# Gated cross-attention, channel mixing, multi-head attention and top-2 mixture-of-experts layers

A Trainium2 kernel in raw Bass, and a series of changes to it. Each change is traced through the code, then its result is given.

The first phase walks the batch in pairs: each of the `IT` turns works on buffers `u` = 0 and 1, the tensor engine fills PSUM banks `tb`, `mb` and `ring`, the scalar and vector engines read them, and the Pool engine works in SBUF and issues the scatters. Each token's row, with its destination number and weight, is scattered by indirect DMA into `slots_dram`, grouped by expert and padded to tiles of 128. The second phase runs `TILES` = 39 tiles alternately through two buffers: `load_slots`, `take_in`, `hidden`, `glu` with `gate`, and `send`, which scatters weighted rows into `hidden_dram`. A last phase adds the two expert rows of each token, projects them and stores the output. Counting semaphores, most begun at `START` = 1 by the engine that raises them, order the steps.

## The inputs

The reference program's inputs, by name, type and shape:

~~~text
x: float32 [8, 256, 256]
ctx_1024: float32 [8, 77, 256]
g_xattn: float32 [2]
g_ffn: float32 [2]
L0_ffn_W_r: float32 [256, 256]
L0_ffn_W_k: float32 [256, 256]
L0_ffn_W_v: float32 [256, 256]
L0_ffn_mu_r: float32 [256]
L0_ffn_mu_k: float32 [256]
L1_xattn_w_q: float32 [256, 256]
L1_xattn_b_q: float32 [256]
L1_xattn_w_kv: float32 [256, 512]
L1_xattn_b_kv: float32 [512]
L1_xattn_w_out: float32 [256, 256]
L1_xattn_b_out: float32 [256]
L1_ffn_Wg: float32 [8, 256]
L1_ffn_W1: float32 [8, 1024, 256]
L1_ffn_b1: float32 [8, 1024]
L1_ffn_Wo: float32 [256, 512]
L1_ffn_bo: float32 [256]
~~~

## The kernel

This version passes the check below. Parts that the changes do not touch are left out, as marked.

~~~python
from contextlib import ExitStack
import numpy as np
import concourse.bass as bass
from concourse import mybir
from concourse.alu_op_type import AluOpType as ALU
F32 = mybir.dt.float32
BF16 = mybir.dt.bfloat16
U32 = mybir.dt.uint32
I32 = mybir.dt.int32
ACT = mybir.ActivationFunctionType
AX_X = mybir.AxisListType.X
P = 128
B, T, D = 8, 256, 256
KT = D // P
TT = T // P
C = 77
H, HD = 16, 16
HB = P // HD
E, TOPK = 8, 2
F = 512
FT = F // P
IT = B // 2
EPS = 1e-5
CAP = B * T + P
TILES = (B * T * TOPK + E * (P - 1)) // P
IDLE = TILES - B * T * TOPK // P
SLOTS = E * CAP + IDLE * P
ROW = D + 16
QT = 4
START = 1
VEC_STEPS = 82
def start(eng, *sems, value=START):
    for s in sems:
        for one in s if isinstance(s, list) else [s]:
            eng.sem_inc(one, value)
class Steps:
    def __init__(self, eng, sem, base):
        self.eng, self.sem, self.base, self.n = eng, sem, base, 0
    def done(self, instruction):
        self.n += 1
        instruction.then_inc(self.sem, 1)
    def wait(self):
        self.eng.wait_ge(self.sem, self.base + self.n)
def build(nc, d, out):
    with ExitStack() as ctx:
        def sb(name, shape, dt=F32):
            return ctx.enter_context(nc.sbuf_tensor(name, shape, dt))
        def sem(name):
            return ctx.enter_context(nc.semaphore(name))
        def pair(make, name, *a):
            return [make(f"{name}{u}", *a) for u in range(2)]
# ... lines 52 to 67 left out
        iotas = sb("iotas", [P, 2, E])
        tile_no = sb("tile_no", [1, TILES + 1])
        half_power = sb("half_power", [P, TT])
        zeros = sb("zeros", [P, ROW])
        numbers = sb("numbers", [P, 2 * TT + 1])
        carrier = sb("carrier", [P, 9])
        table_in = sb("table_in", [P, 1])
        x = pair(sb, "x", [P, TT, D])
        z = pair(sb, "z", [P, TT, D])
        stats = pair(sb, "stats", [P, TT, 6])
        mv = pair(sb, "mv", [P, TT, 2])
        vare = pair(sb, "vare", [P, TT])
        rstd = pair(sb, "rstd", [P, TT])
# ... lines 81 to 154 left out
        bank = [ctx.enter_context(nc.psum_tensor(f"bank{i}", [P, 512], F32)) for i in range(8)]
        tb, mb, ring = bank[0:2], bank[2:4], bank[4:8]
        slots_dram = nc.dram_tensor("slots_dram", (SLOTS, ROW), F32, kind="Internal").ap()
        hidden_dram = nc.dram_tensor("hidden_dram", (TOPK * B * T + P, F), F32, kind="Internal").ap()
# ... lines 159 to 179 left out
            pair(sem, n) for n in ("var3_ready", "rstd3_ready", "z3_ready", "z3T_ps", "aT3_ready"))
        lg_ps, dl_ready, el_ready, oh_ready, rank_ps, slot_ready = (
            pair(sem, n) for n in ("lg_ps", "dl_ready", "el_ready", "oh_ready", "rank_ps", "slot_ready"))
        rank_taken = pair(sem, "rank_taken")
        sent_first, sent, z3_free, meta_put = (pair(sem, n) for n in ("sent_first", "sent", "z3_free", "meta_put"))
        vec_step = sem("vec_step")
        tab_step, tab_ready, pad_done = sem("tab_step"), sem("tab_ready"), sem("pad_done")
        sl_in, slT_ps, slT_ready, hh_ps, gate_ready, sig_ready, gh_ready = (
            pair(sem, n) for n in ("sl_in", "slT_ps", "slT_ready", "hh_ps", "gate_ready", "sig_ready", "gh_ready"))
        val_ready = pair(sem, "val_ready")
        number_ready, g_sent, g_free = (pair(sem, n) for n in ("number_ready", "g_sent", "g_free"))
        got_in = [sem(f"got_in{q}") for q in range(QT)]
        sum_ready, sumT_ps, sumT_ready, out4_ps, y_ready = (
            sem(n) for n in ("sum_ready", "sumT_ps", "sumT_ready", "out4_ps", "y_ready"))
        y_out_done = pair(sem, "y_out_done")
        s_init = sem("s_init")
        block = ctx.enter_context(nc.Block())
        def m_tok(u):
            return mb[u][:, :].rearrange("p (t d) -> p t d", t=TT)
        def t_chan(u):
            return tb[u][:, :].rearrange("p (k t) -> p k t", k=KT)
        def flat(a):
            return a.rearrange("p a b -> p (a b)")
        @block.sync
        def _(sp):
            def load_x(n, u):
                sp.dma_start(x[u][:, :, :], d["x"][bass.ds(n, 1), :, :].rearrange(
                    "n (t p) d -> p (n t) d", p=P)).then_inc(x_in[u], 16)
            def load_context(n, u):
                sp.dma_start(cxT[u][:, :, :], d["ctxT"][bass.ds(n, 1), :, :].rearrange(
                    "n (k p) c -> p (n k) c", p=P)).then_inc(cx_in[u], 16)
                sp.dma_start(cx[u][:, :], d["ctx"][bass.ds(n, 1), :, :].rearrange(
                    "n c d -> (n c) d")).then_inc(cx_in[u], 16)
            def load_expert(e):
                sp.dma_start(w_1[:, bass.ds(e, 1), :, :].rearrange("p e k f -> p (e k) f"),
                             d["w_1"][bass.ds(e, 1), :, :].rearrange("e (k p) f -> p (e k) f", p=P)).then_inc(s_w1, 16)
            start(sp, x_in, cx_in, sl_in, got_in, y_out_done)
            for u in range(2):
                load_x(u, u)
            for u in range(2):
                load_context(u, u)
            for t, n in ((rows, "rows"), (headmask, "headmask"), (w_g, "w_g"), (ident16, "ident16"),
                         (negsel16, "negsel"), (tri_ones16, "tri_ones"), (iotas, "iotas"), (tile_no, "tile_no"),
                         (numbers, "numbers")):
                sp.dma_start(t[:], d[n]).then_inc(s_small, 16)
            with sp.Fori(0, IT - 1) as i:
                for u in range(2):
                    sp.wait_ge(x2_done[u], START + i + 1)
# ... lines 228 to 236 left out
            for u in range(2):
                sp.wait_ge(xk_ready[u], START + IT)
                sp.wait_ge(o_ps[u], START + IT)
            sp.dma_start(b_1[:, 0:E // 2, :], d["b_1"][:, 0:E // 2, :]).then_inc(s_b1, 16)
            sp.wait_ge(pv_done, START + 16 * IT)
            sp.dma_start(b_1[:, E // 2:E, :], d["b_1"][:, E // 2:E, :]).then_inc(s_b1, 16)
            sp.wait_ge(s_init, 10)
            sp.wait_ge(tab_ready, 1)
            for e in range(E):
                at = sp.value_load(fill_i[0:1, e:e + 1], min_val=0, max_val=E * CAP - P)
                sp.dma_start(slots_dram[bass.ds(at, P), :], zeros[:, :]).then_inc(pad_done, 16)
            sp.wait_ge(pad_done, 16 * E)
            sp.wait_ge(s_idle, 16 * IDLE)
            for u in range(2):
                sp.wait_ge(sent_first[u], 16 * TT * IT)
                sp.wait_ge(sent[u], 16 * TT * IT)
            def load_slots(j, i, u):
                row = sp.value_load(tile_r[0:1, bass.ds(j, 1)], min_val=0, max_val=SLOTS - P)
                sp.wait_ge(slT_ps[u], START + i)
                sp.wait_ge(number_ready[u], START + i)
                sp.dma_start(sl[u], slots_dram[bass.ds(row, P), :]).then_inc(sl_in[u], 16)
            with sp.Fori(0, TILES // 2) as i:
                for u in range(2):
                    load_slots(2 * i + u, i, u)
            load_slots(TILES - 1, TILES // 2, 0)
            def load_hidden(i, q):
                sp.wait_ge(sum_ready, QT * i + q + 1)
                sp.dma_start(got[q], hidden_dram[0:TOPK * B * T, :].rearrange(
                    "(i q p k) f -> q i p (k f)", q=QT, p=P, k=TOPK)[q, bass.ds(i, 1), :, :].rearrange(
                    "i p f -> p (i f)")).then_inc(got_in[q], 16)
            def store(i, u):
                sp.wait_ge(y_ready, QT * i + TT * (u + 1) + QT)
                sp.dma_start(out.rearrange("(i u) (t p) d -> u i p t d", u=2, p=P)[u, bass.ds(i, 1), :, :, :].rearrange(
                    "i p t d -> p (i t) d"),
                             y_out[u][:, :, :]).then_inc(y_out_done[u], 16)
            sp.wait_ge(g_sent[0], 16 * (TILES // 2 + 1))
            sp.wait_ge(g_sent[1], 16 * (TILES // 2))
            sp.wait_ge(gh_ready[0], START + TILES // 2 + 1)
            sp.wait_ge(gh_ready[1], START + TILES // 2)
            for q in range(QT):
                load_hidden(0, q)
            with sp.Fori(0, IT - 1) as i:
# ... lines 279 to 287 left out
        def _(pool):
            start(pool, rstd_ready, kbd_ready, kbd16_ready, rstd3_ready, z3_free, meta_put, number_ready, g_free)
            pool.memset(half_power[:, :], -0.5).then_inc(s_init, 1)
            for u in range(2):
                pool.memset(aTs[u][:, :, 0:1], 0.0).then_inc(s_init, 1)
                pool.memset(v[u][:, :, HD:HD + 1], 1.0).then_inc(s_init, 1)
            pool.memset(ones_row[:, :], 1.0).then_inc(s_init, 1)
            pool.memset(zeros[:, :], 0.0).then_inc(s_init, 1)
            for u in range(2):
                pool.memset(z3[u][:, :, D:ROW], 0.0).then_inc(s_init, 1)
            pool.wait_ge(s_init, 9)
            def inverse_deviation(i, k):
                for u in range(2):
# ... lines 301 to 303 left out
            def keys(i):
                for dst, ready, used in ((kbd16, kbd16_ready, s_ps), (kbd, kbd_ready, st_ps)):
                    for u in range(2):
                        pool.wait_ge(kT_ready[u], START + i + 1)
                        pool.wait_ge(used, START + 16 * i)
                        for k in range(KT):
                            pool.tensor_tensor(
                                dst[u][:, k * HB:(k + 1) * HB, :],
                                kT[u][:, k, :].unsqueeze(1).to_broadcast([P, HB, C]),
                                headmask[:, :].unsqueeze(2).to_broadcast([P, HB, C]), ALU.mult).then_inc(ready[u], 1)
            def turn(i, more):
                if more:
                    inverse_deviation(i + 1, 0)
                for u in range(2):
                    pool.wait_ge(var3_ready[u], START + i + 1)
                    pool.tensor_tensor(rstd3[u][:, :], vare3[u][:, :], half_power[:, :], ALU.pow)\
                        .then_inc(rstd3_ready[u], 1)
                if more:
                    inverse_deviation(i + 1, 1)
                    keys(i + 1)
                    inverse_deviation(i + 1, 2)
                for k, counts in enumerate((sent_first, sent)):
                    for u in range(2):
                        if k == 0:
                            pool.wait_ge(slot_ready[u], START + i + 1)
                        else:
                            pool.wait_ge(sent_first[u], 16 * TT * (i + 1))
                        pool.tensor_tensor(z3[u][:, :, D:D + 2], meta[:, k, TT * u:TT * (u + 1), :],
                                           zeros[:, 0:2 * TT].rearrange("p (t c) -> p t c", t=TT), ALU.add)\
                            .then_inc(meta_put[u], 1)
                        pool.wait_ge(meta_put[u], START + TOPK * i + k + 1)
                        pool.tensor_tensor(carrier[:, 3 + u:4 + u], zeros[:, 0:1], zeros[:, 0:1], ALU.add)
                        for t in range(TT):
                            c = k * TT + t
                            pool.indirect_dma_start(
                                out=slots_dram, out_offset=bass.IndirectOffsetOnAxis(ap=slot[u][:, c:c + 1], axis=0),
                                in_=z3[u][:, t, :], in_offset=None).then_inc(counts[u], 16)
                for u in range(2):
                    pool.wait_ge(sent[u], 16 * TT * (i + 1))
                    pool.tensor_tensor(carrier[:, 7 + u:8 + u], zeros[:, 0:1], zeros[:, 0:1], ALU.add)\
                        .then_inc(z3_free[u], 1)
# ... lines 345 to 348 left out
            inverse_deviation(0, 2)
            pool.tensor_copy(zeros[:, D:D + 1], numbers[:, 2 * TT:2 * TT + 1]).then_inc(s_init, 1)
            pool.wait_ge(s_init, 10)
            for i in range(IDLE):
                pool.dma_start(slots_dram[E * CAP + i * P:E * CAP + (i + 1) * P, :],
                               zeros[:, :]).then_inc(s_idle, 16)
            with pool.Fori(0, IT - 1) as i:
                turn(i, True)
            turn(IT - 1, False)
            def free(i, u):
                pool.wait_ge(g_sent[u], 16 * (i + 1))
                pool.tensor_tensor(carrier[:, 1 + u:2 + u], zeros[:, 0:1], zeros[:, 0:1], ALU.add)\
                    .then_inc(g_free[u], 1)
            def send(i, u, previous=None):
                pool.wait_ge(sl_in[u], START + 16 * (i + 1))
                pool.wait_ge(gh_ready[u], START + i)
                pool.tensor_tensor(weight[u][:, :], sl[u][:, D + 1:D + 2], zeros[:, 0:1], ALU.add)
                pool.tensor_copy(number[u], sl[u][:, D:D + 1]).then_inc(number_ready[u], 1)
                pool.wait_ge(number_ready[u], START + i + 1)
                pool.wait_ge(gh_ready[u], START + i + 1)
                pool.tensor_tensor(carrier[:, 5 + u:6 + u], zeros[:, 0:1], zeros[:, 0:1], ALU.add)
                if previous is not None:
                    free(*previous)
                pool.indirect_dma_start(out=hidden_dram, out_offset=bass.IndirectOffsetOnAxis(ap=number[u], axis=0),
                                        in_=g_h[u], in_offset=None).then_inc(g_sent[u], 16)
            send(0, 0)
            with pool.Fori(0, TILES // 2) as i:
                send(i, 1, (i, 0))
                send(i + 1, 0, (i, 1))
        @block.scalar
        def _(act):
            for t, n in ((ident, "ident"), (w_kv, "w_kv"), (gates, "gates"), (chan, "chan")):
                act.dma_start(t[:], d[n]).then_inc(s_first, 16)
            for t, n in ((w_r, "w_r"), (w_k, "w_k"), (w_v, "w_v"), (w_q, "w_q"), (w_out, "w_out"), (w_o, "w_o")):
                act.dma_start(t[:], d[n]).then_inc(s_w, 16)
            start(act, aT_ready, ge_ready, kT_ready, th_ready, rk_ready, ka_ready, q16_ready, q_ready, mT_ready, exp_done, attT_ready, aT3_ready,
                  el_ready, slT_ready, sig_ready)
            start(act, sumT_ready, value=QT)
            act.wait_ge(s_first, 64)
            act.activation(tg[:, :], gates[:, :], ACT.Tanh).then_inc(s_tg, 1)
            def table(function):
                act.activation(table_in[:, :], half_tg[:, :], function)
            def transposed(i, k, u, before):
                dst = aTs[u][:, :, 1:T + 1] if k == 1 else aT[u][:, :, :]
                act.wait_ge(zT_ps[u], START + 3 * i + k + 1)
                before()
                act.activation(dst, t_chan(u), ACT.Copy).then_inc(aT_ready[u], 1)
            def layer0_context(i):
                for u in range(2):
                    transposed(i, 0, u, lambda: act.wait_ge(q_ps[u], START + i))
                for u in range(2):
                    act.wait_ge(h_ps[u], START + i + 1)
# ... lines 401 to 410 left out
            def layer0_mix(i, router):
                for u in range(2):
                    transposed(i, 1, u, lambda: act.wait_ge(lg_ps[u], START + i))
                for u in range(2):
                    act.wait_ge(r_ps[u], START + i + 1)
                    act.wait_ge(attT_ps[u], START + i)
                    act.activation(flat(th[u][:, :, :]), tb[u][:, :], ACT.Tanh, scale=0.5).then_inc(th_ready[u], 1)
                    act.wait_ge(kk_ps[u], START + i + 1)
                    act.wait_ge(y_ps[u], START + i)
                    act.activation(flat(ka[u][:, :, :]), mb[u][:, :], ACT.Relu).then_inc(rk_ready[u], 1)
                    act.wait_ge(rk_ready[u], START + i + 1)
                    act.activation(flat(ka[u][:, :, :]), flat(ka[u][:, :, :]), ACT.Square).then_inc(ka_ready[u], 1)
                router()
            def queries(i):
                for u in range(2):
                    transposed(i, 2, u, lambda: act.wait_ge(h_ps[u], START + i + 1))
                    act.wait_ge(q_ps[u], START + i + 1)
                    act.wait_ge(s_ps, START + 16 * i)
                    for dst, ready in ((qT16, q16_ready), (qT, q_ready)):
                        for k in range(KT):
                            ins = act.activation(dst[u][:, k, :], mb[u][:, k * T:(k + 1) * T], ACT.Identity,
                                                 bias=chan[:, 2, k:k + 1])
                        ins.then_inc(ready[u], 1)
# ... lines 434 to 436 left out
            def router(i):
                for u in range(2):
                    act.wait_ge(dl_ready[u], START + i + 1)
                    act.activation(el[:, TT * u:TT * (u + 1), :], dl[u][:, :, :], ACT.Exp).then_inc(el_ready[u], 1)
            def turn(i, more):
                maxima(i, 0)
                for u in range(2):
                    for c in range(H // 2):
                        if u == 0 and c == 2:
                            maxima(i, 1)
                        act.wait_ge(st_ps, START + 16 * i + 8 * u + c + 1)
                        if u == 0 and c == 0:
                            act.wait_ge(pv_done, START + 16 * i)
                        if u == 1:
                            act.wait_ge(pv_done, START + 16 * i + c + 1)
                        act.activation(flat(probs[:, c, :, :]), ring[c % 4][0:C, :], ACT.Exp,
                                       scale=HD ** -0.5).then_inc(exp_done, 1)
                for u in range(2):
                    act.wait_ge(attT_ps[u], START + i + 1)
                    act.activation(attT[u][:, :, 1:T + 1], t_chan(u), ACT.Copy).then_inc(attT_ready[u], 1)
                if more:
                    layer0_context(i + 1)
                for u in range(2):
                    act.wait_ge(z3T_ps[u], START + i + 1)
                    act.wait_ge(out_ps[u], START + i + 1)
                    act.activation(aTs[u][:, :, 1:T + 1], ring[2 + u][:, :].rearrange("p (k t) -> p k t", k=KT),
                                   ACT.Copy).then_inc(aT3_ready[u], 1)
                if more:
                    layer0_mix(i + 1, lambda: router(i))
                    queries(i + 1)
                else:
                    router(i)
            layer0_context(0)
            layer0_mix(0, lambda: None)
            queries(0)
            with act.Fori(0, IT - 1) as i:
                turn(i, True)
            turn(IT - 1, False)
            def take_in(i, u):
                act.wait_ge(slT_ps[u], START + i + 1)
                act.wait_ge(hh_ps[u], START + i)
                act.activation(slT[u], tb[u][:, 0:D].rearrange("p (k t) -> p k t", k=KT), ACT.Copy)\
                    .then_inc(slT_ready[u], 1)
            def gate(i, u):
                act.wait_ge(gate_ready[u], START + i + 1)
                act.wait_ge(gh_ready[u], START + i)
                act.activation(sig_h[u], gate_h[u], ACT.Sigmoid).then_inc(sig_ready[u], 1)
            LAST = TILES // 2
            take_in(0, 0)
            with act.Fori(0, LAST) as i:
                table(ACT.Sigmoid)
                gate(i, 0)
                take_in(i, 1)
                gate(i, 1)
                take_in(i + 1, 0)
            gate(LAST, 0)
            def transposed_sum(i, q):
                act.wait_ge(sumT_ps, QT * i + q + 1 + QT)
                act.wait_ge(out4_ps, QT * i + q + 1)
                act.activation(g_sumT[q], (tb + ring[2:4])[q][:, :].rearrange("p (a b) -> p a b", a=FT), ACT.Copy)\
                    .then_inc(sumT_ready, 1)
# ... lines 498 to 501 left out
        def _(pe):
            start(pe, zT_ps, h_ps, k_ps, o_ps, r_ps, kk_ps, y_ps, v_ps, q_ps, s_ps, mT_ps, st_ps, pv_done, attT_ps, out_ps,
                  z3T_ps, lg_ps, rank_ps, slT_ps, hh_ps)
            start(pe, sumT_ps, out4_ps, value=QT)
            pe.wait_ge(s_first, 64)
            def transposes(dst, src):
                for kt in range(KT):
# ... lines 509 to 511 left out
            def transpose(i, k, u):
                pe.wait_ge(z_ready[u], START + 3 * i + k + 1)
                transposes(t_chan(u), z[u]).then_inc(zT_ps[u], 1)
# ... lines 515 to 547 left out
            def layer0_mix(i, router):
# ... lines 549 to 551 left out
                def receptance(u):
                    pe.wait_ge(aT_ready[u], START + 3 * i + 2)
                    pe.wait_ge(xr_ready[u], START + i + 1)
                    by_token(tb[u][:, :].rearrange("p (t d) -> p t d", t=TT), xr[u], w_r).then_inc(r_ps[u], 1)
                def key(u):
                    pe.wait_ge(xk_ready[u], START + i + 1)
                    by_channel(mb[u][:, :].rearrange("p (k t) -> p k t", k=KT), w_k, xk[u]).then_inc(kk_ps[u], 1)
                def value(u):
                    pe.wait_ge(ka_ready[u], START + i + 1)
                    by_token(m_tok(u), ka[u], w_v).then_inc(y_ps[u], 1)
                receptance(0)
                key(0)
# ... lines 564 to 574 left out
            def queries(i):
                def project(u):
                    pe.wait_ge(aT_ready[u], START + 3 * i + 3)
                    by_channel(mb[u][:, :].rearrange("p (k t) -> p k t", k=KT), w_q, aT[u]).then_inc(q_ps[u], 1)
                def scores(u, chunks):
                    pe.wait_ge(q16_ready[u], START + i + 1)
                    pe.wait_ge(kbd16_ready[u], START + KT * (i + 1))
                    for c in chunks:
                        t, hq = c // 4, c % 4
                        if c >= 4:
                            pe.wait_ge(max_done, START + 16 * i + 8 * u + c - 3)
                        elif u == 1:
                            pe.wait_ge(max_done, START + 16 * i + c + 5)
                        elif c == 0:
                            pe.wait_ge(exp_done, START + 16 * i)
                            for b in range(2):
                                pe.wait_ge(rank_taken[b], START + i)
                                pe.wait_ge(v_ready[b], START + i + 1)
                        pe.matmul(ring[c % 4][:, 0:4 * C], qT16[u][:, hq // 2, t * P:(t + 1) * P],
                                  flat(kbd16[u][:, 4 * hq:4 * hq + 4, :]), start=True, stop=True).then_inc(s_ps, 1)
                pe.wait_ge(th_ready[0], START + i + 1)
                transpose(i, 2, 0)
                project(0)
                pe.wait_ge(th_ready[1], START + i + 1)
                transpose(i, 2, 1)
                scores(0, range(0, 4))
                project(1)
                scores(0, range(4, 8))
                scores(1, range(0, 8))
# ... lines 604 to 621 left out
            def ranks_of(i):
                for u in range(2):
# ... lines 624 to 627 left out
                    ins.then_inc(rank_ps[u], 1)
            def turn(i, more):
                maxima(i, 0)
                for u in range(2):
                    pe.wait_ge(q_ready[u], START + i + 1)
                    pe.wait_ge(kbd_ready[u], START + KT * (i + 1))
                    pe.wait_ge(mT_ready[u], START + i + 1)
                    for c in range(8):
                        if c >= 4:
                            pe.wait_ge(exp_done, START + 16 * i + 8 * u + c - 3)
                        elif u == 0:
                            pe.wait_ge(max_done, START + 16 * i + 8 + c + 5)
                        else:
                            pe.wait_ge(exp_done, START + 16 * i + c + 5)
                        if u == 0 and c == 2:
                            maxima(i, 1)
                        for h in (2 * c, 2 * c + 1):
                            dst = ring[c % 4][0:C, (h % 2) * T:(h % 2 + 1) * T]
                            pe.matmul(dst, negsel16[:, h, :], mT[u][:, :], start=True, stop=False)
                            ins = pe.matmul(dst, kbd[u][:, h, :], qT[u][:, h // HB, :], start=False, stop=True)
                        ins.then_inc(st_ps, 1)
                        if c >= 2:
                            weigh(i, u, c - 2)
                    weigh(i, u, 6)
                    weigh(i, u, 7)
                for u in range(2):
                    pe.wait_ge(att_ready[u], START + i + 1)
                    transposes(t_chan(u), att[u]).then_inc(attT_ps[u], 1)
                for u in range(2):
                    pe.wait_ge(attT_ready[u], START + i + 1)
                    by_token(m_tok(u), attT[u][:, :, 1:T + 1], w_out).then_inc(out_ps[u], 1)
                    if more:
                        transpose(i + 1, 0, u)
                if more:
                    layer0_hidden(i + 1)
                for u in range(2):
                    pe.wait_ge(z3_ready[u], START + i + 1)
                    transposes(ring[2 + u][:, :].rearrange("p (k t) -> p k t", k=KT), z3[u]).then_inc(z3T_ps[u], 1)
                if more:
                    layer0_context(i + 1)
                for u in range(2):
                    pe.wait_ge(aT3_ready[u], START + i + 1)
                    for t in range(TT):
                        for kt in range(KT):
                            ins = pe.matmul(ring[u][:, t * E:(t + 1) * E], aTs[u][:, kt, 1 + t * P:1 + (t + 1) * P],
                                            w_g[:, kt, :], start=(kt == 0), stop=(kt == KT - 1))
                    ins.then_inc(lg_ps[u], 1)
                if more:
                    layer0_mix(i + 1, lambda: ranks_of(i))
                    queries(i + 1)
                else:
                    ranks_of(i)
# ... lines 680 to 682 left out
            layer0_context(0)
            pe.wait_ge(s_w, 96)
            pe.wait_ge(s_small, 144)
            layer0_mix(0, lambda: None)
# ... lines 687 to 689 left out
            turn(IT - 1, False)
            pe.wait_ge(tab_ready, 1)
            pe.wait_ge(s_w1, 16 * E)
            def take_in(i, u):
                pe.wait_ge(sl_in[u], START + 16 * (i + 1))
                pe.wait_ge(slT_ready[u], START + i)
                for kt in range(KT):
                    ins = pe.transpose(tb[u][:, kt * P:(kt + 1) * P], sl[u][:, kt * P:(kt + 1) * P], ident[:, :])
                ins.then_inc(slT_ps[u], 1)
            hid = [[mb[0], mb[1]], [ring[0], ring[1]]]
            def hidden(j, i, u):
                e = pe.value_load(tile_w[0:1, bass.ds(j, 1)], min_val=0, max_val=E - 1)
                pe.wait_ge(slT_ready[u], START + i + 1)
                pe.wait_ge(gh_ready[u], START + i)
                for m in (1, 0):
                    for kt in range(KT):
                        ins = pe.matmul(hid[u][m][:, :], slT[u][:, kt, :],
                                        w_1[:, bass.ds(e, 1), kt, m * F:(m + 1) * F].rearrange("p e f -> p (e f)"),
                                        start=(kt == 0), stop=(kt == KT - 1))
                    ins.then_inc(hh_ps[u], 1)
            LAST = TILES // 2
            take_in(0, 0)
            with pe.Fori(0, LAST) as i:
                hidden(2 * i, i, 0)
                take_in(i, 1)
                hidden(2 * i + 1, i, 1)
                take_in(i + 1, 0)
            hidden(2 * LAST, LAST, 0)
            def transpose_sum(i, q):
                pe.wait_ge(sum_ready, QT * i + q + 1 + QT)
                pe.wait_ge(sumT_ready, QT * i + q + 1)
                for a in range(FT):
                    ins = pe.transpose((tb + ring[2:4])[q][:, a * P:(a + 1) * P],
                                       g_sum[q][:, a * P:(a + 1) * P], ident[:, :])
                ins.then_inc(sumT_ps, 1)
            def project(i, q):
                pe.wait_ge(sumT_ready, QT * i + q + 1 + QT)
                pe.wait_ge(y_ready, QT * i + q + 1)
                for a in range(FT):
                    ins = pe.matmul((mb + ring[0:2])[q][:, 0:D], g_sumT[q][:, a, :], w_o[:, a, :],
                                    start=(a == 0), stop=(a == FT - 1))
                ins.then_inc(out4_ps, 1)
            def last_turn(i, more):
                for q in range(QT):
                    if q < QT - 1:
# ... lines 735 to 743 left out
        def _(dve):
            start(dve, var_ready, z_ready, g_ready, xr_ready, xk_ready, v_ready, x2_done, max_done, mx_ready, att_ready,
                  dl_ready, var3_ready, z3_ready, rank_taken,
                  oh_ready, slot_ready, gate_ready, gh_ready, val_ready)
            start(dve, sum_ready, y_ready, value=QT)
            dve.wait_ge(s_init, 9)
            dve.wait_ge(s_first, 64)
            dve.wait_ge(s_tg, 1)
            dve.tensor_scalar(half_tg[:, :], tg[:, 1:2], 0.5, None, ALU.mult).then_inc(s_const, 1)
            def residual(i, u):
                return xres[:, bass.ds(2 * i + u, 1), :, :].rearrange("p n t d -> p (n t) d")
            def statistics(c, src, buffers, ready):
                stats_u, mv_u, vare_u = buffers
                dve.memset(carrier[:, 0:1], 0.0)
                for t in range(TT):
                    c.done(dve.bn_stats(stats_u[:, t, :], src[:, t, :]))
                c.wait()
                dve.memset(carrier[:, 0:1], 0.0)
                for t in range(TT):
                    c.done(dve.bn_aggr(mv_u[:, t, :], stats_u[:, t, :]))
                c.wait()
                dve.tensor_scalar(vare_u[:, :], mv_u[:, :, 1], EPS, None, ALU.add).then_inc(ready, 1)
            def moments(u):
                return stats[u], mv[u], vare[u]
# ... lines 768 to 780 left out
            def layer0_gate(i, c):
                for u in range(2):
                    dve.wait_ge(ge_ready[u], START + i + 1)
                    dve.wait_ge(o_ps[u], START + i)
                    dve.tensor_tensor(gT[u], ge[u], mb[u][0:C, 0:T], ALU.mult).then_inc(g_ready[u], 1)
            def layer0_context(i, c):
                for u in range(2):
# ... lines 788 to 880 left out
            def layer0_mix(i, c):
                for u in range(2):
                    dve.wait_ge(y_ps[u], START + i + 1)
                    dve.wait_ge(th_ready[u], START + i + 1)
                    c.done(dve.scalar_tensor_tensor(flat(yb[u][:, :, :]), flat(th[u][:, :, :]), 1.0, mb[u][:, :],
                                                    ALU.add, ALU.mult))
                    c.wait()
                    dve.scalar_tensor_tensor(flat(residual(i, u)), flat(yb[u][:, :, :]), half_tg[:, 0:1],
                                             flat(x[u][:, :, :]), ALU.mult, ALU.add).then_inc(x2_done[u], 1)
                    dve.wait_ge(x2_done[u], START + i + 1)
                    statistics(c, residual(i, u), moments(u), var_ready[u])
                    normalise(i, 2, u, residual(i, u))
                    if u == 1:
                        continue
                    for w in range(2):
                        dve.wait_ge(v_ps[w], START + i + 1)
                        dve.wait_ge(pv_done, START + 16 * i)
                        dve.tensor_tensor(v[w][:, :, 0:HD], ring[2 + w][0:C, 0:D].rearrange("p (h c) -> p h c", h=H),
                                          rows[0:C, 0, :].rearrange("p (h c) -> p h c", h=H), ALU.add)\
                            .then_inc(v_ready[w], 1)
            def maxima(i, c):
                for u in range(2):
# ... lines 903 to 910 left out
                    dve.tensor_copy(flat(mx16[u][:, :, :]), flat(mx[u][:, :, :])).then_inc(mx_ready[u], 1)
            def turn(i, c, more):
                for u in range(2):
                    for t in range(TT):
                        c.done(dve.tensor_tensor(residual(i, u)[:, t, :], residual(i, u)[:, t, :], rows[:, 1, :], ALU.add))
                if more:
                    layer0_enter(i + 1, c)
                for u in range(2):
                    dve.wait_ge(pv_done, START + 16 * i + 8 * u + 8)
                    for t in range(TT):
                        ps = (mb, tb)[t][u][:, 0:H * (HD + 1)].rearrange("p (h c) -> p h c", h=H)
                        c.done(dve.reciprocal(rden[u][:, t, :], ps[:, :, HD]))
                    c.wait()
                    for t in range(TT):
                        ps = (mb, tb)[t][u][:, 0:H * (HD + 1)].rearrange("p (h c) -> p h c", h=H)
                        ins = dve.tensor_tensor(att[u][:, t, :].rearrange("p (h c) -> p h c", h=H), ps[:, :, 0:HD],
                                                rden[u][:, t, :].unsqueeze(2).to_broadcast([P, H, HD]), ALU.mult)
                    ins.then_inc(att_ready[u], 1)
                for u in range(2):
                    dve.wait_ge(out_ps[u], START + i + 1)
                    c.done(dve.scalar_tensor_tensor(flat(residual(i, u)), mb[u][:, :], tg[:, 2:3],
                                                    flat(residual(i, u)), ALU.mult, ALU.add))
                    c.wait()
                    statistics(c, residual(i, u), (stats3[u], mv3[u], vare3[u]), var3_ready[u])
                if more:
                    layer0_gate(i + 1, c)
                for u in range(2):
                    dve.wait_ge(rstd3_ready[u], START + i + 1)
                    dve.wait_ge(z3T_ps[u], START + i)
                    dve.wait_ge(z3_free[u], START + i)
                    for t in range(TT):
                        ins = dve.tensor_scalar(z3[u][:, t, 0:D], residual(i, u)[:, t, :], mv3[u][:, t, 0:1],
                                                rstd3[u][:, t:t + 1], ALU.subtract, ALU.mult)
                    ins.then_inc(z3_ready[u], 1)
                if more:
                    layer0_context(i + 1, c)
                if more:
                    layer0_shift(i + 1, c)
                choose(i, c)
                if more:
                    layer0_mix(i + 1, c)
                take_ranks(i, c)
                if more:
                    maxima(i + 1, c)
                weights(i, c)
                place(i, c)
                if more:
                    output_bias(i, c)
                return c.n
            c = Steps(dve, vec_step, 0)
            layer0_enter(0, c)
            layer0_gate(0, c)
            layer0_context(0, c)
            layer0_shift(0, c)
            dve.wait_ge(s_small, 144)
            dve.tensor_copy(fill[:, :], iotas[:, 1, :]).then_inc(s_const, 1)
            dve.tensor_scalar(rows[:, 1, :], rows[:, 1, :], tg[:, 2:3], None, ALU.mult).then_inc(s_const, 1)
            dve.tensor_scalar(rows[:, 2, :], rows[:, 2, :], tg[:, 3:4], None, ALU.mult).then_inc(s_const, 1)
            dve.wait_ge(s_const, 4)
            layer0_mix(0, c)
            maxima(0, c)
            steps = c.n
            with dve.Fori(0, IT - 1) as i:
                made = turn(i, Steps(dve, vec_step, steps + VEC_STEPS * i), True)
                assert made == VEC_STEPS, made
            last = Steps(dve, vec_step, steps + VEC_STEPS * (IT - 1))
            turn(IT - 1, last, False)
            c = Steps(dve, tab_step, 0)
            c.done(dve.tensor_copy(fill_i[:, :], fill[0:1, :]))
            c.done(dve.tensor_tensor(filled[:, :], fill[:, :], iotas[:, 1, :], ALU.subtract))
            c.wait()
            c.done(dve.tensor_scalar(filled_i[:, :], filled[:, :], float(P - 1), None, ALU.add))
            c.wait()
            c.done(dve.tensor_scalar(filled_i[:, :], filled_i[:, :], 7, None, ALU.arith_shift_right))
            c.wait()
            c.done(dve.tensor_copy(ntiles[:, :], filled_i[:, :]))
# ... lines 987 to 1003 left out
            c.wait()
            dve.tensor_copy(filled[:, :], ntiles[:, :]).then_inc(tab_ready, 1)
            output_bias(IT - 1, last)
            hid = [[mb[0], mb[1]], [ring[0], ring[1]]]
            dve.wait_ge(s_b1, 32)
            dve.wait_ge(tab_ready, 1)
            def glu(j, i, u):
                e = dve.value_load(tile_w[0:1, bass.ds(j, 1)], min_val=0, max_val=E - 1)
                def bias(m):
                    return b_1[:, bass.ds(e, 1), m * F:(m + 1) * F].rearrange("p e f -> p (e f)")
                dve.wait_ge(hh_ps[u], START + 2 * i + 1)
                dve.wait_ge(sig_ready[u], START + i)
                dve.tensor_tensor(gate_h[u], hid[u][1][:, :], bias(1), ALU.add).then_inc(gate_ready[u], 1)
                dve.wait_ge(hh_ps[u], START + 2 * i + 2)
                dve.tensor_tensor(val_h[u], hid[u][0][:, :], bias(0), ALU.add).then_inc(val_ready[u], 1)
                dve.wait_ge(val_ready[u], START + i + 1)
                dve.wait_ge(sig_ready[u], START + i + 1)
                dve.wait_ge(number_ready[u], START + i + 1)
                dve.wait_ge(g_free[u], START + i)
                dve.scalar_tensor_tensor(g_h[u], val_h[u], weight[u][:, 0:1], sig_h[u], ALU.mult, ALU.mult)\
                    .then_inc(gh_ready[u], 1)
            with dve.Fori(0, TILES // 2) as i:
                for u in range(2):
                    glu(2 * i + u, i, u)
            glu(TILES - 1, TILES // 2, 0)
            def add(i, q):
                dve.wait_ge(got_in[q], START + 16 * (i + 1))
                dve.wait_ge(sumT_ps, QT * i + q + 1)
                dve.tensor_tensor(g_sum[q], got[q][:, 0:F], got[q][:, F:2 * F], ALU.add).then_inc(sum_ready, 1)
            def finish(i, q):
                u, t = q // TT, q % TT
                dve.wait_ge(out4_ps, QT * i + q + 1 + QT)
                dve.wait_ge(y_out_done[u], START + 16 * i)
                dve.tensor_tensor(y_out[u][:, t, :], (mb + ring[0:2])[q][:, 0:D], residual(i, u)[:, t, :], ALU.add)\
                    .then_inc(y_ready, 1)
            def last_turn(i, more):
                for q in range(QT):
                    if q < QT - 2:
# ... lines 1042 to 1050 left out
def kernel(x, ctx_1024, g_xattn, g_ffn, L0_ffn_W_r, L0_ffn_W_k, L0_ffn_W_v, L0_ffn_mu_r, L0_ffn_mu_k,
# ... lines 1052 to 1056 left out
    def blocks(w):
        w = np.asarray(w)
        return np.ascontiguousarray(w.reshape(-1, P, w.shape[1]).transpose(1, 0, 2))
# ... lines 1060 to 1062 left out
    def per_channel(a):
        return np.asarray(a).reshape(KT, P).T
# ... lines 1065 to 1099 left out
    for name, a in arrays.items():
        feed[f"in_{name}"] = a
        d[name] = nc.dram_tensor(f"in_{name}", a.shape, mybir.dt.from_np(a.dtype), kind="ExternalInput").ap()
    out = nc.dram_tensor("out_0_dram", (B, T, D), F32, kind="ExternalOutput").ap()
# ... lines 1104 to 1106 left out
~~~

## The check

Each version is built for the chip and then run in the instruction-level simulator with its race detector on. The run must end, and the outputs must be finite and agree with the reference within bounds. A version can fail by a data race (a PSUM bank conflict among them), a semaphore race, a deadlock, NaN or inf, wrong values, a read of memory that it has not written, or a refusal by the build. The simulator fills memory that was never written with NaN and refuses most reads of bytes that still belong to an earlier tile.

## Change 1, to the kernel above

~~~diff
--- before.py
+++ after.py
@@ -71,7 +71,6 @@
         zeros = sb("zeros", [P, ROW])
         numbers = sb("numbers", [P, 2 * TT + 1])
         carrier = sb("carrier", [P, 9])
-        table_in = sb("table_in", [P, 1])
         x = pair(sb, "x", [P, TT, D])
         z = pair(sb, "z", [P, TT, D])
         stats = pair(sb, "stats", [P, TT, 6])
@@ -253,7 +252,7 @@
             def load_slots(j, i, u):
                 row = sp.value_load(tile_r[0:1, bass.ds(j, 1)], min_val=0, max_val=SLOTS - P)
                 sp.wait_ge(slT_ps[u], START + i)
-                sp.wait_ge(number_ready[u], START + i)
+                sp.wait_ge(number_ready[u], START + 2 * i)
                 sp.dma_start(sl[u], slots_dram[bass.ds(row, P), :]).then_inc(sl_in[u], 16)
             with sp.Fori(0, TILES // 2) as i:
                 for u in range(2):
@@ -362,9 +361,10 @@
             def send(i, u, previous=None):
                 pool.wait_ge(sl_in[u], START + 16 * (i + 1))
                 pool.wait_ge(gh_ready[u], START + i)
-                pool.tensor_tensor(weight[u][:, :], sl[u][:, D + 1:D + 2], zeros[:, 0:1], ALU.add)
+                pool.tensor_tensor(weight[u][:, :], sl[u][:, D + 1:D + 2], zeros[:, 0:1], ALU.add)\
+                    .then_inc(number_ready[u], 1)
                 pool.tensor_copy(number[u], sl[u][:, D:D + 1]).then_inc(number_ready[u], 1)
-                pool.wait_ge(number_ready[u], START + i + 1)
+                pool.wait_ge(number_ready[u], START + 2 * i + 2)
                 pool.wait_ge(gh_ready[u], START + i + 1)
                 pool.tensor_tensor(carrier[:, 5 + u:6 + u], zeros[:, 0:1], zeros[:, 0:1], ALU.add)
                 if previous is not None:
@@ -386,8 +386,6 @@
             start(act, sumT_ready, value=QT)
             act.wait_ge(s_first, 64)
             act.activation(tg[:, :], gates[:, :], ACT.Tanh).then_inc(s_tg, 1)
-            def table(function):
-                act.activation(table_in[:, :], half_tg[:, :], function)
             def transposed(i, k, u, before):
                 dst = aTs[u][:, :, 1:T + 1] if k == 1 else aT[u][:, :, :]
                 act.wait_ge(zT_ps[u], START + 3 * i + k + 1)
@@ -484,7 +482,6 @@
             LAST = TILES // 2
             take_in(0, 0)
             with act.Fori(0, LAST) as i:
-                table(ACT.Sigmoid)
                 gate(i, 0)
                 take_in(i, 1)
                 gate(i, 1)
@@ -1018,7 +1015,7 @@
                 dve.tensor_tensor(val_h[u], hid[u][0][:, :], bias(0), ALU.add).then_inc(val_ready[u], 1)
                 dve.wait_ge(val_ready[u], START + i + 1)
                 dve.wait_ge(sig_ready[u], START + i + 1)
-                dve.wait_ge(number_ready[u], START + i + 1)
+                dve.wait_ge(number_ready[u], START + 2 * i + 2)
                 dve.wait_ge(g_free[u], START + i)
                 dve.scalar_tensor_tensor(g_h[u], val_h[u], weight[u][:, 0:1], sig_h[u], ALU.mult, ALU.mult)\
                     .then_inc(gh_ready[u], 1)
~~~

The change gives the `weight` write its own increment of `number_ready`, rescales three waits to two counts per tile, and removes `table` with its `table_in` buffer. Two things are to be checked: whether every wait on `number_ready[u]` covers both increments of the tile whose `sl[u]`, `weight[u]` or `number[u]` it guards, and whether the scalar engine's `gate` needs nothing that `table(ACT.Sigmoid)` provided.

`number_ready` is in the Pool engine's `start` list, so it begins at 1. `send` now adds one at the `weight` write and one at the `number` copy. After tiles 0 to i-1 of buffer `u` the count is 1 + 2i, and after tile i it is 1 + 2(i + 1). `load_slots` waits for `START + 2 * i`, so both Pool reads of the old `sl[u]` are over before the DMA overwrites it. `send` and `glu` wait for `START + 2 * i + 2`, which takes both increments of tile i, so `weight[u]` and `number[u]` are current. Both increments precede `send`'s wait for `gh_ready[u]` at `START + i + 1`, so no circle arises.

`table(ACT.Sigmoid)` read `half_tg`, wrote `table_in` and raised no semaphore. `gate` reads `gate_h[u]` behind `gate_ready[u]` and writes `sig_h[u]`. The Trainium skill's page "ScalarE: Activation LUTs" states that the compiler back end puts a table load before every activation that needs one. `gate` therefore takes neither data, order nor its table from the removed call.

Verdict: it passes the check.

Result: the version passed the check.

## Change 2, on top of change 1

~~~diff
--- before.py
+++ after.py
@@ -260,13 +260,11 @@
             load_slots(TILES - 1, TILES // 2, 0)
             def load_hidden(i, q):
                 sp.wait_ge(sum_ready, QT * i + q + 1)
-                sp.dma_start(got[q], hidden_dram[0:TOPK * B * T, :].rearrange(
-                    "(i q p k) f -> q i p (k f)", q=QT, p=P, k=TOPK)[q, bass.ds(i, 1), :, :].rearrange(
-                    "i p f -> p (i f)")).then_inc(got_in[q], 16)
+                sp.dma_start(got[q], hidden_dram[0:TOPK * B * T, :].rearrange("(m p k) f -> m p (k f)", p=P, k=TOPK)
+                             [bass.ds(QT * i + q, 1), :, :].rearrange("m p f -> p (m f)")).then_inc(got_in[q], 16)
             def store(i, u):
                 sp.wait_ge(y_ready, QT * i + TT * (u + 1) + QT)
-                sp.dma_start(out.rearrange("(i u) (t p) d -> u i p t d", u=2, p=P)[u, bass.ds(i, 1), :, :, :].rearrange(
-                    "i p t d -> p (i t) d"),
+                sp.dma_start(out[bass.ds(2 * i + u, 1), :, :].rearrange("n (t p) d -> p (n t) d", p=P),
                              y_out[u][:, :, :]).then_inc(y_out_done[u], 16)
             sp.wait_ge(g_sent[0], 16 * (TILES // 2 + 1))
             sp.wait_ge(g_sent[1], 16 * (TILES // 2))
~~~

The change rewrites the DRAM access patterns of `load_hidden` and `store` so that one computed index replaces a split axis and a separate loop index. Two things are to be checked: whether row block `QT * i + q` of `hidden_dram` holds, in the same order, the elements that `got[q]` received before, and whether `out[bass.ds(2 * i + u, 1)]` matches `y_out[u]` in batch and token order.

`hidden_dram[0:TOPK * B * T, :]` has 4096 rows. The old pattern `(i q p k)` with q = 4, p = 128 and k = 2 puts element (i, q, p, k) at row ((4i + q) · 128 + p) · 2 + k. The new pattern `(m p k)` has 16 blocks and puts (m, p, k) at row (m · 128 + p) · 2 + k, and m is `QT * i + q` = 4i + q. Both give 128 partitions with `(k f)` along the row, so `got[q]` has k = 0 in `0:F` and k = 1 in `F:2 * F`, as `add` reads it. With i at most 3 the block index ends at 15. The `sum_ready` wait and the `got_in[q]` increment stay.

The old output pattern split batch as `(i u)`, so the batch was 2i + u, and the token was t · 128 + p. The new one selects batch `2 * i + u`, at most 7, and `n (t p) d -> p (n t) d` keeps token t · 128 + p with t ahead of d. `finish` fills `y_out[u][:, t, :]` from `residual(i, u)`, which is batch `2 * i + u` too. Both DMAs move the same elements behind the same waits.

Verdict: it passes the check.

Result: the version passed the check.

## Change 3, to the kernel above

~~~diff
--- before.py
+++ after.py
@@ -420,6 +420,7 @@
                     act.activation(flat(ka[u][:, :, :]), mb[u][:, :], ACT.Relu).then_inc(rk_ready[u], 1)
                     act.wait_ge(rk_ready[u], START + i + 1)
                     act.activation(flat(ka[u][:, :, :]), flat(ka[u][:, :, :]), ACT.Square).then_inc(ka_ready[u], 1)
+                table(ACT.Exp)
                 router()
             def queries(i):
                 for u in range(2):
@@ -462,6 +463,7 @@
                     act.activation(aTs[u][:, :, 1:T + 1], ring[2 + u][:, :].rearrange("p (k t) -> p k t", k=KT),
                                    ACT.Copy).then_inc(aT3_ready[u], 1)
                 if more:
+                    table(ACT.Tanh)
                     layer0_mix(i + 1, lambda: router(i))
                     queries(i + 1)
                 else:
@@ -474,7 +476,7 @@
             turn(IT - 1, False)
             def take_in(i, u):
                 act.wait_ge(slT_ps[u], START + i + 1)
-                act.wait_ge(hh_ps[u], START + i)
+                act.wait_ge(hh_ps[u], START + 2 * i)
                 act.activation(slT[u], tb[u][:, 0:D].rearrange("p (k t) -> p k t", k=KT), ACT.Copy)\
                     .then_inc(slT_ready[u], 1)
             def gate(i, u):
@@ -485,10 +487,10 @@
             take_in(0, 0)
             with act.Fori(0, LAST) as i:
                 table(ACT.Sigmoid)
+                take_in(i, 1)
                 gate(i, 0)
-                take_in(i, 1)
+                take_in(i + 1, 0)
                 gate(i, 1)
-                take_in(i + 1, 0)
             gate(LAST, 0)
             def transposed_sum(i, q):
                 act.wait_ge(sumT_ps, QT * i + q + 1 + QT)
@@ -697,7 +699,7 @@
                     ins = pe.transpose(tb[u][:, kt * P:(kt + 1) * P], sl[u][:, kt * P:(kt + 1) * P], ident[:, :])
                 ins.then_inc(slT_ps[u], 1)
             hid = [[mb[0], mb[1]], [ring[0], ring[1]]]
-            def hidden(j, i, u):
+            def hidden(j, i, u, between=lambda: None):
                 e = pe.value_load(tile_w[0:1, bass.ds(j, 1)], min_val=0, max_val=E - 1)
                 pe.wait_ge(slT_ready[u], START + i + 1)
                 pe.wait_ge(gh_ready[u], START + i)
~~~

The change adds `table` calls for Exp and Tanh, moves each `take_in` ahead of a `gate` on the scalar engine, doubles the `hh_ps` count in `take_in`, and gives `hidden` a `between` parameter. Two things are to be checked: whether each reordered `take_in` gets its `slT_ps` and `hh_ps` counts without needing the `gate` after it, and whether `half_tg` is written before the earliest `table` reads it.

The scalar loop now runs `take_in(i, 1)`, `gate(i, 0)`, `take_in(i + 1, 0)`, `gate(i, 1)`. `take_in(i, 1)` awaits `slT_ps[1]` from the tensor engine, behind `hidden(2 * i, i, 0)`. That needs the earlier `take_in(i, 0)` and `gh_ready[0]` at `START + i`, so `gate(i - 1, 0)`. `take_in(i + 1, 0)` rests on `hidden(2 * i + 1, i, 1)`, which needs `take_in(i, 1)` and `gate(i - 1, 1)`. All are earlier on the queue. The row loads need `number_ready`, which `send` raises before waiting for its own tile's `gh_ready`; the `gh_ready` counts awaited before that belong to earlier tiles, whose `gate` calls are also earlier on the queue. `hidden` adds 2 to `hh_ps[u]` per tile, so `START + 2 * i` is tiles 0 to i-1, already issued. `between` is passed nowhere.

The vector engine's first arithmetic writes `half_tg`. The earliest `table` is `table(ACT.Exp)` in `layer0_mix(0, lambda: None)`, after `kk_ps[u]` at `START + 1`. `key` raises that after `xk_ready[u]` passes `START`, and `xk_ready` is in the vector engine's `start` list. That engine's queue is strict FIFO, so `half_tg` precedes the read.

Verdict: it passes the check.

Result: the version passed the check.

## Change 4, to the kernel above

~~~diff
--- before.py
+++ after.py
@@ -1018,7 +1018,7 @@
                 dve.tensor_tensor(val_h[u], hid[u][0][:, :], bias(0), ALU.add).then_inc(val_ready[u], 1)
                 dve.wait_ge(val_ready[u], START + i + 1)
                 dve.wait_ge(sig_ready[u], START + i + 1)
-                dve.wait_ge(number_ready[u], START + i + 1)
+                dve.wait_ge(number_ready[u], START + 2 * i + 2)
                 dve.wait_ge(g_free[u], START + i)
                 dve.scalar_tensor_tensor(g_h[u], val_h[u], weight[u][:, 0:1], sig_h[u], ALU.mult, ALU.mult)\
                     .then_inc(gh_ready[u], 1)
~~~

The change makes `glu` wait for `number_ready[u]` to reach `START + 2 * i + 2` in place of `START + i + 1`. Two things are to be checked: whether `send` can bring `number_ready[u]` to that count before it waits on the `gh_ready[u]` that this `glu` raises, and whether `weight[u]` holds tile `i`'s value when `scalar_tensor_tensor` reads it.

`number_ready[0]` begins at 1, and `send(0, 0)` raises it once, at the `number` copy, to 2. The first `glu` has i = 0 and u = 0 and now waits for `START + 2 * i + 2` = 3. The next unit would come from the copy in `send(1, 0)`. Before that the Pool engine must leave `send(0, 0)`, where `pool.wait_ge(gh_ready[u], START + i + 1)` asks for 2. `gh_ready[0]` stands at 1, its start value. Its next unit is the `.then_inc(gh_ready[u], 1)` on the `scalar_tensor_tensor` that follows the new wait in `glu`. The vector engine waits for the Pool engine's second copy for buffer 0, and the Pool engine waits for the vector engine's first product.

`weight[0]` is written by the Pool instruction ahead of the `number` copy, so one increment already stands for tile 0's weight. `send(1, 0)` may replace it only after `gh_ready[0]` reaches 2. The value is therefore right at a count of 2, yet its reader asks for 3 and never issues.

Verdict: it deadlocks.

Result: the version deadlocked.

~~~text
DeadlockException: Deadlock detected!
simulate(): machine quiescent with 6 timeline(s) still parked — deadlock:
  Core 0: DVE waits for PL, PL waits for DVE.
  The program has branches, so an instruction said to be still to come may never run.
  Core 0: DVE is stuck at I-3245 (EventSemaphore, just before kernel.py:1023): number_ready0 (Sem237) is 2 and must be >= 3. PL I-688 (TensorCopy, kernel.py:366) would add 1, but comes 18 instructions after I-652, where PL is stuck.
  Core 0: PL is stuck at I-652 (TensorTensor, kernel.py:369): gh_ready0 (Sem233) is 1 and must be >= 2. DVE I-3246 (TensorScalarPtr, kernel.py:1023) would add 1, but comes 1 instruction after I-3245, where DVE is stuck; 1 more instruction would add to it.
[cut]
~~~

## Change 5, on top of change 2

~~~diff
--- before.py
+++ after.py
@@ -352,11 +352,7 @@
             with pool.Fori(0, IT - 1) as i:
                 turn(i, True)
             turn(IT - 1, False)
-            def free(i, u):
-                pool.wait_ge(g_sent[u], 16 * (i + 1))
-                pool.tensor_tensor(carrier[:, 1 + u:2 + u], zeros[:, 0:1], zeros[:, 0:1], ALU.add)\
-                    .then_inc(g_free[u], 1)
-            def send(i, u, previous=None):
+            def send(i, u):
                 pool.wait_ge(sl_in[u], START + 16 * (i + 1))
                 pool.wait_ge(gh_ready[u], START + i)
                 pool.tensor_tensor(weight[u][:, :], sl[u][:, D + 1:D + 2], zeros[:, 0:1], ALU.add)\
@@ -365,14 +361,18 @@
                 pool.wait_ge(number_ready[u], START + 2 * i + 2)
                 pool.wait_ge(gh_ready[u], START + i + 1)
                 pool.tensor_tensor(carrier[:, 5 + u:6 + u], zeros[:, 0:1], zeros[:, 0:1], ALU.add)
-                if previous is not None:
-                    free(*previous)
                 pool.indirect_dma_start(out=hidden_dram, out_offset=bass.IndirectOffsetOnAxis(ap=number[u], axis=0),
                                         in_=g_h[u], in_offset=None).then_inc(g_sent[u], 16)
+            def free(i, u):
+                pool.wait_ge(g_sent[u], 16 * (i + 1))
+                pool.tensor_tensor(carrier[:, 1 + u:2 + u], zeros[:, 0:1], zeros[:, 0:1], ALU.add)\
+                    .then_inc(g_free[u], 1)
             send(0, 0)
             with pool.Fori(0, TILES // 2) as i:
-                send(i, 1, (i, 0))
-                send(i + 1, 0, (i, 1))
+                send(i, 1)
+                free(i, 0)
+                send(i + 1, 0)
+                free(i, 1)
         @block.scalar
         def _(act):
             for t, n in ((ident, "ident"), (w_kv, "w_kv"), (gates, "gates"), (chan, "chan")):
~~~

The change takes `free` out of `send` and calls it after the indirect DMA of the other buffer's tile has been issued. Two things are to be checked: whether no `send` waits on a `gh_ready[u]` count whose `glu` needs a `g_free[u]` increment from a later `free`, and whether `glu` overwrites `g_h[u]` only after `g_sent[u]` shows the earlier transfer complete.

`free(i, 0)` stands ahead of `send(i + 1, 0)`, whose `glu` needs `g_free[0]` at `START + i + 1`. `free(i - 1, 1)` ends the pass before `send(i, 1)`, whose `glu` needs `g_free[1]` at `START + i`. No `send` waits on a later `free`. Each `free` waits for `g_sent[u]` at `16 * (i + 1)` before raising `g_free[u]`, so `g_h[u]` is safe.

Both buffers' transfers write `hidden_dram`. In the version it starts from, `free(*previous)` ran before `indirect_dma_start`, so each scatter after the first waited for the other buffer's. Now `send(i + 1, 0)` issues with `g_sent[1]` awaited only to 16i, while `send(i, 1)` raises it to 16(i + 1). The Trainium skill's page "DMA: Bandwidth & Descriptors" says nothing but an awaited semaphore orders DMAs across engines.

Rows do repeat: 39 tiles hold 4992 slots for 4096 real rows, and padding takes its number from the 128 values in `zeros[:, D:D + 1]`. Padding has weight 0, so a chip would store zeros in either order; the two unordered writes still break the race rule.

Verdict: it fails with a data race.

Result: the version failed with a data race.

~~~text
RaceCondition: Single-core race (core 0)
WRITE(hidden_dram) without proper synchronization with prior op WRITE(hidden_dram) that updates g_sent1 to 288, but this WRITE only waited on g_sent1 >= 272. Both are SDMA packets (numbered per (queue, engine) ring, over the whole run, in the order their producers registered them): prior is packet #74 on SWDGE queue 0 (qPoolDynamic) engine 10; current is packet #75 on SWDGE queue 0 (qPoolDynamic) engine 0: different SDMA engines of one queue, and nothing but a waited semaphore orders packets across engines. Remedy: wait the earlier DMA's semaphore before issuing the later one, or keep every pa [cut]
[cut]
~~~
